# A change to a kernel

A Trainium2 kernel in raw Bass. Each change is traced through the code before it is run; then its result is given, and at the end why.

## The inputs

From the reference program:

~~~python
kernel_name = 'mk_xattn_seq_d4_seqx_r8_4e1169'
~~~

The reference program's inputs, by name, type and shape:

~~~text
x: float32 [2, 256, 128]
ctx_1024: float32 [2, 512, 128]
itok_BxS2_4_31999: int32 [2, 512]
ctxb_2048x64: float32 [2, 512, 64]
mask_BxS2_bf1: bool [2, 512]
L0_xattn_qkv_w: float32 [384, 128]
L0_xattn_qkv_b: float32 [384]
L0_xattn_self_out_w: float32 [128, 128]
L0_xattn_self_out_b: float32 [128]
L0_xattn_q_w: float32 [128, 128]
L0_xattn_q_b: float32 [128]
L0_xattn_kv_w: float32 [256, 128]
L0_xattn_kv_b: float32 [256]
L0_xattn_cross_out_w: float32 [128, 128]
L0_xattn_cross_out_b: float32 [128]
L0_xattn_w12: float32 [1024, 128]
L0_xattn_b12: float32 [1024]
L0_xattn_w3: float32 [128, 512]
L0_xattn_b3: float32 [128]
L0_xattn_ln1_g: float32 [128]
L0_xattn_ln1_b: float32 [128]
L0_xattn_ln2_g: float32 [128]
L0_xattn_ln2_b: float32 [128]
L0_xattn_ln3_g: float32 [128]
L0_xattn_ln3_b: float32 [128]
L1_xattn_A: float32 [64, 64]
L1_xattn_Bmat: float32 [128, 64]
L1_xattn_Cmat: float32 [64, 128]
L1_xattn_W_in: float32 [128, 128]
L1_xattn_b_in: float32 [128]
L1_xattn_W_qkv: float32 [384, 128]
L1_xattn_b_qkv: float32 [384]
L1_xattn_W_o: float32 [128, 128]
L1_xattn_b_o: float32 [128]
L1_xattn_W_prog: float32 [128, 64]
L1_xattn_b_prog: float32 [128]
L1_xattn_g1: float32 [128]
L1_xattn_beta1: float32 [128]
L1_xattn_g2: float32 [128]
L1_xattn_beta2: float32 [128]
L2_xattn_sa_wq: float32 [128, 128]
L2_xattn_sa_bq: float32 [128]
L2_xattn_sa_wk: float32 [128, 128]
L2_xattn_sa_bk: float32 [128]
L2_xattn_sa_wv: float32 [128, 128]
L2_xattn_sa_bv: float32 [128]
L2_xattn_sa_g: float32 [128]
L2_xattn_sa_b: float32 [128]
L2_xattn_ca_wq: float32 [128, 128]
L2_xattn_ca_bq: float32 [128]
L2_xattn_ca_wk: float32 [128, 128]
L2_xattn_ca_bk: float32 [128]
L2_xattn_ca_wv: float32 [128, 128]
L2_xattn_ca_bv: float32 [128]
L2_xattn_ca_g: float32 [128]
L2_xattn_ca_b: float32 [128]
L2_xattn_ffn_w1: float32 [128, 128]
L2_xattn_ffn_b1: float32 [128]
L2_xattn_ffn_w2: float32 [128, 128]
L2_xattn_ffn_b2: float32 [128]
L2_xattn_ffn_g: float32 [128]
L2_xattn_ffn_b: float32 [128]
L3_xattn_Wq: float32 [128, 128]
L3_xattn_Wk: float32 [128, 128]
L3_xattn_Wv: float32 [128, 128]
L3_xattn_Wo: float32 [128, 128]
L3_xattn_g_q: float32 [128]
L3_xattn_g_c: float32 [128]
L3_xattn_g_out: float32 [128]
~~~

## The kernel

This version passes the check below. Parts that the changes do not touch are left out, as marked.

~~~python
from contextlib import ExitStack
import numpy as np
import concourse.bass as bass
from concourse import mybir
ALU = mybir.AluOpType
ACT = mybir.ActivationFunctionType
AX_X = mybir.AxisListType.X
F32 = mybir.dt.float32
BF16 = mybir.dt.bfloat16
U8 = mybir.dt.uint8
B, T, D = 2, 256, 128
S2 = 512
QT = T // 128
S_STATE, P_PROG, F_FF = 64, 64, 512
BIG = 1e30
PARTS = 3
TERM_ROWS = 96
MASK_ROW = 48
TERMS = 6
Q_TERM = [0, 0, 0, 1, 1, 2]
K_TERM = [0, 1, 2, 0, 1, 0]
HEADS = [16, 16, 8, 16, 16, 16]
KEYS = [T, S2, S2, T, S2, S2]
SA0, CA0, CA1, SA2, CA2, CA3 = range(6)
SCALE = [8 ** -0.5, 8 ** -0.5, 0.25, 1.0 / 16.0, 1.0, 8 ** -0.5]
UNITS = [(layer, b) for layer in range(6) for b in range(B)]
W_COLS = {}
# ... lines 28 to 35 left out
W_TOTAL = _at
W_FIRST = W_COLS["o0"][0]
W_NEXT = W_COLS["w12"][0]
ONES_AT = (0, 1, 2, 3, 4, 10)
COLS = ["bq0", "bk0", "bq1", "bk1", "bq2", "bk2", "bq3", "bk3", "bq4", "bk4", "g_ln1", "b_ln1", "g_ln2", "b_ln2",
        "g_x1", "b_x1", "g_x2", "b_x2", "b_in", "g_sa", "b_sa", "g_ca", "b_ca", "b_f1", "g_q", "g_c"] + \
       [f"b12_{i}" for i in range(8)]
COL = {n: i for i, n in enumerate(COLS)}
ROWS = ["bv0", "bo0", "bv1", "bo1", "b3", "bv2", "bo2", "bprog", "bv3", "bv4", "bf2"]
ROW = {n: i for i, n in enumerate(ROWS)}
TOKS = ["g_ln1", "b_ln1", "g_ln2", "b_ln2", "g_ln3", "b_ln3", "g_sa", "b_sa", "g_ca", "b_ca", "g_ffn", "b_ffn", "g_out"]
TOK = {n: i for i, n in enumerate(TOKS)}
def bf16_parts(x):
    parts = []
    x = np.float32(x)
    for _ in range(PARTS):
        p = np.float32((np.array(x, np.float32).view(np.uint32) & np.uint32(0xFFFF0000)).view(np.float32))
        if p != 0:
            parts.append(float(p))
        x = np.float32(x - p)
    return parts
SLOPES = (2.0 ** (-8.0 * np.arange(1, 17, dtype=np.float32) / 16)).astype(np.float32)
SLOPE_PARTS = [(h, p) for h in range(16) for p in bf16_parts(SLOPES[h])]
SLOPE_OF = [[n for n, (hh, _) in enumerate(SLOPE_PARTS) if hh == h] for h in range(16)]
ROOT2 = float(np.sqrt(np.float32(2.0)))
POWERS = [SLOPE_OF[h][0] for h in range(1, 16, 2)]
assert all(len(SLOPE_OF[h]) == 1 for h in range(1, 16, 2)) and all(b - a == POWERS[1] - POWERS[0] for a, b in zip(POWERS, POWERS[1:]))
GROUPS = [(u, g) for u, (layer, _) in enumerate(UNITS) for g in range(HEADS[layer] // 4)]
GROUP_AT = {ug: gi for gi, ug in enumerate(GROUPS)}
STEPS = [(gi, kt) for gi, (u, _) in enumerate(GROUPS) for kt in range(KEYS[UNITS[u][0]] // 128)]
STEP_AT = {s: n for n, s in enumerate(STEPS)}
RING = 3
WARM_UP = (14, 3, 2, 1)
FIRST_BURST = 10
IN_SCAN = [("maskprep",), ("mod1",), ("mod2",), ("flag",), ("pre", 0), ("preT", 0), ("pre", 1), ("preT", 1)] + \
          [x for u in (8, 9) for x in (("kproj", u), ("ksplit", u), ("kload", u), ("vproj", u))] + \
          [("cnorm", 10), ("cT", 10), ("kproj", 10), ("ksplit", 10), ("kload", 10), ("vproj", 10),
           ("cnorm", 11), ("cT", 11), ("kproj", 11), ("ksplit", 11), ("vproj", 11)]
PIECES = {"mod1": 2, "mod2": 2, "flag": 1, "pre": 2, "preT": 2, "kproj": 4, "vproj": 4, "cT": 4}
PIECE_AT = {6 + 4 * n: x for n, x in enumerate((item, i) for item in IN_SCAN for i in range(PIECES.get(item[0], 0)))}
assert max(PIECE_AT) < T - 8
def heads_of(gi):
    u, g = GROUPS[gi]
    if UNITS[u][0] == SA0:
        first = 8 * (g % 2) + g // 2
        return list(range(first, first + 8, 2))
    return list(range(4 * g, 4 * g + 4))
def slots(gi):
    h = heads_of(gi)
    return slice(h[0], h[3] + 1, h[1] - h[0])
def exp_scale(gi):
    return ROOT2 if UNITS[GROUPS[gi][0]][0] == SA0 and heads_of(gi)[0] % 2 == 0 else 1.0
def last_step(u):
    return max(n for n, (gi, _) in enumerate(STEPS) if GROUPS[gi][0] == u) + 1
def tiles(gi):
    n = S2 // KEYS[UNITS[GROUPS[gi][0]][0]]
    return [(qt, j, n) for qt in range(QT) for j in range(0, 4, n)]
def chain(u):
    layer = UNITS[u][0]
# ... lines 95 to 111 left out
def layer_of(item):
    return UNITS[item[1]][0]
def parts(item):
    kind, layer = item[0], UNITS[GROUPS[item[1]][0]][0] if item[0] in ("scores", "shift", "finish") else None
    if kind == "scores":
        last = item[2] == len(tiles(item[1])) - 1
# ... lines 118 to 146 left out
def needs():
    n = {}
    def line(items, *first):
        before = list(first)
        for item in items:
            n.setdefault(item, []).extend(before)
            before = [item]
    last_group = lambda u: GROUP_AT[(u, HEADS[UNITS[u][0]] // 4 - 1)]
    last_values = lambda u: ("values", last_step(u) - 1)
    for gi, (u, g) in enumerate(GROUPS):
        layer, b = UNITS[u]
# ... lines 158 to 160 left out
        for kt in range(KEYS[layer] // 128):
# ... lines 162 to 168 left out
        gi, kt = STEPS[s]
# ... lines 170 to 175 left out
    for u, (layer, b) in enumerate(UNITS):
# ... lines 177 to 194 left out
    for item, what in ((("kload", 0), "k0"), (("qload", 1), "q1"), (("kload", 1), "k1"), (("kload", 4), "late")):
# ... lines 196 to 207 left out
        line([("vproj", u)], ("vclear", u))
    for b in range(B):
        line([("kload", 2 + b)], ("kclear", b))
    order = [0, 1, 2, 3, 4, 5, 6, 7]
    source = {6: [("xT", 0)], 7: [("xT", 1)], 4: [("cT", 4)], 5: [("cT", 5)]}
    for i, u in enumerate(order):
        line([("kproj", u), *([] if UNITS[u][0] in (SA0, SA2) else [("krest", u)]), ("ksplit", u), ("kload", u)], *source.get(u, []), *([("ksplit", order[i - 1])] if i else []))
        line([("vproj", u)], *source.get(u, []))
    line([("kload", 5)], last_values(0))
    line([("kload", 11)], ("scan",), last_values(7))
    contexts = [4, 5]
    line([("ctxstats",)], ("kproj", 1))
    for i, u in enumerate(contexts):
        line([("cnorm", u), ("cT", u)], ("ctxstats",))
        if i:
            line([("cnorm", u)], ("cT", contexts[i - 1]))
            line([("cT", u)], ("kproj", contexts[i - 1]), ("vproj", contexts[i - 1]))
    for f in range(4):
        line([("glu", 3, f)], ("ffout", 2))
    line([("relu", 9)], ("ffout", 8))
    line([("win", 4)], ("ffout", 3))
    line([("win", 5)], ("uproj", 4))
    line([("oproj", 5), ("warm", 0), ("nT", 5, "a"), ("warm", 1), ("win", 5), ("warm", 2), ("uproj", 5), ("warm", 3), ("scan",)])
    line([("scan",)], ("uproj", 4), ("uproj", 5), ("finish", last_group(5)), ("vproj", 5), ("kload", 5), last_values(1))
    for b in range(B):
        line([("xT", b), ("qproj", 2 * SA2 + b), ("qsplit", 2 * SA2 + b), ("qload", 2 * SA2 + b)], ("scan",))
        line([("ssm", b)], ("xT", b), ("shift", GROUP_AT[(6, 0)]))
# ... lines 235 to 237 left out
    for kind in ("qproj", "kproj", "vproj"):
        line([(kind, 7)], ("shift", GROUP_AT[(6, 0)]))
    return n
def last_values_of(gi):
    return ("values", STEP_AT[(gi, KEYS[UNITS[GROUPS[gi][0]][0]] // 128 - 1)])
IN_RING = {"scores", "shift", "finish", "attnT", "oproj", "nT", "qproj", "kproj", "vproj", "glu", "ffout", "relu",
           "win", "uproj", "ssm", "xT", "cT", "mod1", "mod2", "flag", "pre", "preT"}
FIRST = {"inputs": 3.0, "step": 0.03, "values": -0.6, "shift": 1.24, "finish": 0.5, "drain": 0.5, "triangle": -0.6, "scores": 0.0}
CHAIN_FIRST, EXTRA_FIRST = 0.51, -0.45
AHEAD = 3
IDLE = 0.3
LEAD = 4
HOP = 0.25
def schedule():
    need = needs()
    done, free, ring, uses, out = {}, {}, [0.0] * RING, 0, []
    extra = {k for k in need if k[0] in ("kproj", "krest", "ksplit", "kload", "vproj", "cnorm", "cT", "ctxstats")
             and (len(k) == 1 or UNITS[k[1]][0] not in (SA0, SA2))}
    left = dict(need)
    at_group = 0
# ... lines 258 to 260 left out
        for item, before in left.items():
# ... lines 262 to 300 left out
        _, item, marks, t = best
        kind = item[0]
        for engine, end in marks:
            free[engine] = end
        if kind in IN_RING:
# ... lines 306 to 328 left out
SCHED = schedule()
BANK = {}
# ... lines 331 to 337 left out
IN_CHAIN = {"stats", "pow", "norm", "tokd", "zadd", "outmul"}
CHAIN = {}
# ... lines 340 to 345 left out
SIDE = {}
# ... lines 347 to 352 left out
KSPLITS = [i[1] for i in SCHED if i[0] == "ksplit"]
KRESTS = [i[1] for i in SCHED if i[0] == "krest"]
CNORMS = [i[1] for i in SCHED if i[0] == "cnorm"]
NORM_COLS = {(SA0, "a"): ("g_ln1", "b_ln1"), (CA0, "a"): ("g_ln2", "b_ln2"), (CA0, "c"): ("g_x1", "b_x1"),
             (CA1, "a"): ("g_x2", "b_x2"), (SA2, "a"): ("g_sa", "b_sa"), (CA2, "a"): ("g_ca", "b_ca"),
             (CA2, "c"): ("g_q", None)}
NORM_TOKS = {(SA0, "a"): ("g_ln1", "b_ln1"), (CA0, "a"): ("g_ln2", "b_ln2"), (CA0, "b"): ("g_ln3", "b_ln3"),
             (SA2, "a"): ("g_sa", "b_sa"), (CA2, "a"): ("g_ca", "b_ca"), (CA2, "b"): ("g_ffn", "b_ffn")}
RMS = {(CA2, "c"), (CA3, "a")}
FROM_X = {(CA0, "c"), (CA1, "a"), (CA2, "c")}
EPS = {True: 1e-6, False: 1e-5}
def build_program(nc, x_tok, x_t, ctx_tok, ctx_t, probs, mask, w, cols, rows, toks, ident, dist, slopes, tri, ones, out):
    with ExitStack() as stack:
        def sb(name, shape, dt=F32):
            return stack.enter_context(nc.sbuf_tensor(name, shape, dt))
        def sem(name):
            return stack.enter_context(nc.semaphore(name))
        w_sb = sb("w_sb", [128, W_TOTAL])
        col_sb = sb("col_sb", [128, len(COLS)])
        row_sb = sb("row_sb", [1, len(ROWS), 128])
        tok_sb = sb("tok_sb", [128, len(TOKS), 128])
        id_sb = sb("id_sb", [128, 128])
# ... lines 375 to 377 left out
        ones_row = sb("ones_row", [1, 128])
        inv_col = sb("inv_col", [128, 1])
# ... lines 380 to 382 left out
        probs_sb = sb("probs_sb", [128, B, 4, P_PROG])
        mask_sb = sb("mask_sb", [1, B, S2], U8)
        flag_row = sb("flag_row", [1, B])
        flag = sb("flag", [128, B])
        pmean = sb("pmean", [P_PROG, B])
        modrow = sb("modrow", [1, B, 128])
# ... lines 389 to 403 left out
        X = [sb(f"X{b}", [128, QT, D]) for b in range(B)]
# ... lines 405 to 407 left out
        XT = [sb(f"XT{b}", [128, T]) for b in range(B)]
# ... lines 409 to 415 left out
        kf = sb("kf", [128, S2])
        kp = [sb(f"kp{i}", [128, PARTS, S2], BF16) for i in range(2)]
# ... lines 418 to 428 left out
        cn = sb("cn", [128, 4, 128])
        cT = sb("cT", [128, S2])
        hT = sb("hT", [128, 4, T])
        mrow = w_sb[0:1, 0:B * S2 // 2].bitcast(BF16).rearrange("p (b t) -> p b t", b=B)
        UT = w_sb[0:S_STATE, 1024:1024 + T * B].rearrange("p (t b) -> p t b", b=B)
        G = w_sb[0:S_STATE, 1536:1536 + T * B].rearrange("p (t b) -> p t b", b=B)
        kp_self = [w_sb[:, at:at + PARTS * T // 2].bitcast(BF16).rearrange("p (n t) -> p n t", n=PARTS) for at in (W_COLS["q1"][0], W_COLS["w3"][0])]
        spare = sb("spare", [128, 1])
        ring = [stack.enter_context(nc.psum_tensor(f"ring{k}", [128, 512], F32)) for k in range(RING)]
        st_ps = [stack.enter_context(nc.psum_tensor(f"st_ps{i}", [128, 1024], F32)) for i in range(2)]
        o_ps = stack.enter_context(nc.psum_tensor("o_ps", [128, 512], F32))
        scan_ps = st_ps[0][0:S_STATE, 0:512]
        z_dram = {u: nc.dram_tensor(f"z_scratch{u}", (16, T, 8), F32).ap() for u in range(12) if UNITS[u][0] in (SA2, CA2)}
# ... lines 442 to 453 left out
        late_cleared = sem("late_cleared")
# ... lines 455 to 468 left out
        keys_split = sem("keys_split")
# ... lines 470 to 474 left out
        values_done = sem("values_done")
# ... lines 476 to 479 left out
        cn_done = sem("cn_done")
        mask_done = sem("mask_done")
# ... lines 482 to 486 left out
        def W(name, k=128):
            at, n = W_COLS[name]
            return w_sb[0:k, at:at + n]
        def C(name):
            return col_sb[:, COL[name]:COL[name] + 1]
        def v_pack(u):
            layer, b = UNITS[u]
            t = (v_self if layer in (SA0, SA2) else v_even if layer in (CA0, CA2) else v_odd)[b]
            return t[:, :].rearrange("p (t h c) -> p t h c", h=HEADS[layer], c=16 if HEADS[layer] == 16 else 32)
        def k_rows(u, first, end):
            layer, b = UNITS[u]
            if layer in (SA0, SA2):
                return k_odd[1][first:end, b * 16 * T:(b + 1) * 16 * T]
            return (k_odd if layer in (CA1, CA3) else k_even)[b][first:end, :]
        def q_rows(u, first, end):
            return q_pack[UNITS[u][1]][first:end, :]
        def head_dim(u):
            return D // HEADS[UNITS[u][0]]
        def q_term(u, n):
            return q_pack[UNITS[u][1]][n:TERMS * head_dim(u):TERMS, :]
        def k_term(u, n):
            layer, b = UNITS[u]
            end = TERMS * head_dim(u)
            if layer in (SA0, SA2):
                return k_odd[1][n:end:TERMS, b * 16 * T:(b + 1) * 16 * T]
            return (k_odd if layer in (CA1, CA3) else k_even)[b][n:end:TERMS, :]
        def claim(e, key):
            k, n = BANK[key]
            if n:
                e.wait_ge(bank_free[k], n)
            return ring[k]
        def filled(e, key):
            k, n = BANK[key]
            e.wait_ge(bank_full[k], n + 1)
            return ring[k]
        def taken(e, key):
            k, n = BANK[key]
            e.wait_ge(bank_free[k], n + 1)
        def full(key):
            return bank_full[BANK[key][0]]
        def free(key):
            return bank_free[BANK[key][0]]
        def key_parts(u):
            return kp_self[UNITS[u][1]] if UNITS[u][0] == SA2 else kp[KSPLITS.index(u) % 2]
        def landings(u):
            return 16 * (TERMS + (u in ONES_AT) + (UNITS[u][0] == CA3))
        def keys_free(e, i):
            if i >= 2 and UNITS[KSPLITS[i]][0] != SA2:
                e.wait_ge(k_landed[KSPLITS[i - 2]], landings(KSPLITS[i - 2]))
        def loaded(e, layer):
            if layer == SA0:
                e.wait_ge(in_first, 64)
            elif layer == CA0:
                e.wait_ge(in_next, 64)
            else:
                e.wait_ge(in_rest, 80)
        def chained(e, key):
            e.wait_ge(chain_s[UNITS[key[1]][1]], CHAIN[key])
        def source_ready(e, u):
            layer, b = UNITS[u]
            if layer == SA0:
                e.wait_ge(in_first, 64)
            elif layer == SA2:
                taken(e, ("xT", b))
            else:
                taken(e, ("nT", u - 2, {CA0: "a", CA1: "c", CA2: "a", CA3: "c"}[layer]))
        def query_source(u):
            layer, b = UNITS[u]
            return xT_in[:, b, :] if layer == SA0 else XT[b][:, :]
        def key_source(e, u):
            layer, b = UNITS[u]
            if layer in (SA0, SA2):
                source_ready(e, u)
                return query_source(u)
            if layer in (CA0, CA2):
                e.wait_ge(in_ctx, 16)
                return ctxT_sb[:, b, :]
            taken(e, ("cT", u))
            return cT[:, :]
# ... lines 566 to 665 left out
        def _(pe):
            pe.wait_ge(consts_set, 2)
            def bias_rows(dst, name, n):
                for i in range(n):
                    pe.matmul(dst[:, i * 128:(i + 1) * 128], ones_row[:, :], row_sb[:, ROW[name], :], start=(i == 0), stop=False, skip_group_check=True)
            def turn(key, src):
                dst = claim(pe, key)
                for qt in range(QT):
                    last = nc.tensor.transpose(dst[:, qt * 128:(qt + 1) * 128], src[:, qt, :], id_sb[:, :])
                last.then_inc(full(key), 1)
# ... lines 676 to 694 left out
            def shift(gi):
                dst = claim(pe, ("shift", gi))
                pe.wait_ge(shift_ready, gi + 1)
                for qt in range(QT):
                    last = nc.tensor.transpose(dst[0:8, qt * 64:(qt + 1) * 64].bitcast(BF16),
                                               shift_p[gi % 2][:, qt, :, :].rearrange("p a h -> p (a h)"), idb_sb[:, :])
                last.then_inc(full(("shift", gi)), 1)
# ... lines 702 to 719 left out
            def values(n):
# ... lines 721 to 747 left out
                else:
                    for j in range(4):
                        last = nc.tensor.matmul(o_ps[32 * j:32 * j + wide, 0:T], v[:, kt, heads_of(gi)[j], :], e[:, j * T:(j + 1) * T],
                                                start=(kt == 0), stop=(kt == last_kt), skip_group_check=True)
                last.then_inc(values_done, 1)
            def keep_clock(n):
                for _ in range(n):
                    nc.tensor.matmul(st_ps[1][:, 0:512], idb_sb[:, :], dist_sb[:, :, :].rearrange("p t k -> p (t k)"), start=True, stop=True)
            def piece(key, i):
                kind, last = key[0], None
                dst = claim(pe, key) if i == 0 else ring[BANK[key][0]]
                if kind == "mod1":
                    for kt in range(4):
                        last = nc.tensor.matmul(dst[0:P_PROG, i:i + 1], probs_sb[:, i, kt, :], inv_col[:, :], start=(kt == 0), stop=(kt == 3))
                elif kind == "mod2":
                    if i == 0:
                        taken(pe, ("mod1",))
                    to = dst[0:1, i * 128:(i + 1) * 128]
                    nc.tensor.matmul(to, ones_row[:, 0:1], row_sb[:, ROW["bprog"], :], start=True, stop=False)
                    last = nc.tensor.matmul(to, pmean[:, i:i + 1], W("prog", P_PROG), start=False, stop=True)
                elif kind == "flag":
                    pe.wait_ge(mask_done, 2)
                    last = nc.tensor.matmul(dst[:, 0:B], ones_row[:, :], flag_row[:, :], start=True, stop=True)
                elif kind == "pre":
                    b = key[1]
                    taken(pe, ("mod2",))
                    to = dst[:, i * 128:(i + 1) * 128]
                    nc.tensor.matmul(to, ones_row[:, :], modrow[:, b, :], start=True, stop=False)
                    last = nc.tensor.matmul(to, UT[:, i * 128:(i + 1) * 128, b], W("cmat", S_STATE), start=False, stop=True)
                elif kind == "preT":
                    taken(pe, ("pre", key[1]))
                    last = nc.tensor.transpose(dst[:, i * 128:(i + 1) * 128], X[key[1]][:, i, :], id_sb[:, :])
                elif kind == "cT":
                    pe.wait_ge(cn_done, CNORMS.index(key[1]) + 1)
                    last = nc.tensor.transpose(dst[:, i * 128:(i + 1) * 128], cn[:, i, :], id_sb[:, :])
                elif kind == "kproj":
                    layer, src = UNITS[key[1]][0], key_source(pe, key[1])
                    last = nc.tensor.matmul(dst[:, i * 128:(i + 1) * 128], W(f"k{layer}"), src[:, i * 128:(i + 1) * 128], start=True, stop=True)
                elif kind == "vproj":
                    layer, src = UNITS[key[1]][0], key_source(pe, key[1])
                    to = dst[:, i * 128:(i + 1) * 128]
                    if layer != CA3:
                        nc.tensor.matmul(to, ones_row[:, :], row_sb[:, ROW[f"bv{layer}"], :], start=True, stop=False)
                    last = nc.tensor.matmul(to, src[:, i * 128:(i + 1) * 128], W(f"v{layer}"), start=(layer == CA3), stop=True)
                if i == PIECES[kind] - 1:
                    last.then_inc(full(key), 1)
            def scan():
                for b in range(B):
                    taken(pe, ("uproj", 2 * CA1 + b))
                pe.wait_ge(exp_done, last_step(2 * CA1 + 1))
                nc.tensor.matmul(scan_ps, W("at", S_STATE), UT[:, :, :].rearrange("p t b -> p (t b)"),
                                 start=True, stop=False, skip_group_check=True).then_inc(scan_pre, 1)
                keep_clock(FIRST_BURST)
                for t in range(2, T):
                    pe.wait_ge(scan_g, t - 1)
                    nc.tensor.matmul(scan_ps[:, (t - 1) * B:t * B], W("at", S_STATE), G[:, t - 1, :], start=False,
                                     stop=(t == T - 1), skip_group_check=True).then_inc(scan_h, 1)
                    if t in PIECE_AT:
                        piece(*PIECE_AT[t])
                    keep_clock(1)
            for item in SCHED:
                kind = item[0]
                if item in IN_SCAN:
# ... lines 811 to 909 left out
                elif kind == "win":
                    u = item[1]
                    taken(pe, ("nT", u, "a"))
                    dst = claim(pe, item)
                    nc.tensor.matmul(dst[:, 0:T], W("win"), XT[UNITS[u][1]][:, :], start=True, stop=True).then_inc(full(item), 1)
                elif kind == "uproj":
                    u = item[1]
                    taken(pe, ("win", u))
                    dst = claim(pe, item)
                    nc.tensor.matmul(dst[0:S_STATE, 0:T], W("bmat"), hT[:, 0, :], start=True, stop=True).then_inc(full(item), 1)
                elif kind == "warm":
                    pe.wait_ge(exp_done, last_step(2 * CA1 + 1))
                    keep_clock(WARM_UP[item[1]])
                elif kind == "scan":
                    scan()
                elif kind == "ssm":
                    b = item[1]
                    dst = claim(pe, item)
                    for qt in range(QT):
                        last = nc.tensor.matmul(dst[:, qt * 128:(qt + 1) * 128], G[:, qt * 128:(qt + 1) * 128, b], W("cmat", S_STATE), start=True, stop=True)
                    last.then_inc(full(item), 1)
        @block.scalar
        def _(act):
            act.dma_start(id_sb[:, :], ident).then_inc(in_ident, 16)
            act.dma_start(row_sb[:, :, :], rows).then_inc(in_first, 16)
            act.dma_start(dist_sb[:, :, :], dist).then_inc(in_const, 16)
            act.dma_start(slope_sb, slopes[:, POWERS[0]:POWERS[-1] + 1:POWERS[1] - POWERS[0], :]).then_inc(in_const, 16)
            act.wait_ge(in_first, 64)
            nc.scalar.activation(half_b[:, :], col_sb[:, COL["b12_0"]:COL["b12_0"] + 4], ACT.Copy, scale=0.5).then_inc(half_set, 1)
            for item in SCHED:
                kind = item[0]
                if item in IN_SCAN:
                    continue
                if kind == "step":
                    n = item[1]
                    act.wait_ge(st_full, n + 1)
                    if n >= 3:
                        act.wait_ge(values_done, n - 2)
                    nc.scalar.activation(probs_e[n % 3][:, :], st_ps[n % 2][:, :], ACT.Exp, scale=exp_scale(STEPS[n][0])).then_inc(exp_done, 1)
                elif kind == "drain":
                    gi = item[1]
# ... lines 951 to 1006 left out
                elif item == ("kload", 0):
                    act.wait_ge(cleared["k0"], 1)
                    act.dma_start(k_rows(0, TERM_ROWS, TERM_ROWS + 2), ones[:, 0:16 * T]).then_inc(k_landed[0], 16)
                    for part in range(PARTS):
                        if part < 2:
                            act.wait_ge(k_parts[0], part + 1)
                        else:
                            act.wait_ge(keys_split, KSPLITS.index(0) + 1)
                        for n in range(TERMS):
                            if K_TERM[n] == part:
                                act.dma_start(k_term(0, n).rearrange("p (h t) -> p h t", t=T), kp[KSPLITS.index(0) % 2][:, part, 0:T]).then_inc(k_landed[0], 16)
                elif kind == "krest":
                    u = item[1]
                    n, i = KEYS[UNITS[u][0]], KSPLITS.index(u)
                    act.wait_ge(keys_rest, KRESTS.index(u) + 1)
                    nc.scalar.activation(kp[i % 2][:, 1, 0:n], kf[:, 0:n], ACT.Copy).then_inc(keys_second, 1)
                elif kind == "vproj":
                    u = item[1]
                    layer, b = UNITS[u]
                    hd, nkt = head_dim(u), KEYS[layer] // 128
                    src = filled(act, item)
                    if u < 6:
                        act.wait_ge(values_cleared, u + 1)
                    if layer == SA2:
                        act.wait_ge(values_done, last_step(2 * SA0 + b))
                    nc.scalar.activation(v_pack(u)[:, :, :, 0:hd], src[:, 0:nkt * 128].rearrange("p (t h d) -> p t h d", t=nkt, d=hd),
                                         ACT.Copy).then_inc(free(item), 1)
                elif kind == "glu":
                    u, f = item[1], item[2]
                    b = UNITS[u][1]
# ... lines 1037 to 1039 left out
                    act.wait_ge(half_set, 1)
                    nc.scalar.activation(glu_t[b][f % 2][:, :], src[:, 0:T], ACT.Tanh, scale=0.5, bias=half_b[:, f:f + 1]).then_inc(gate_done, 1)
                elif kind == "relu":
                    src = filled(act, item)
                    nc.scalar.activation(hT[:, 0, :], src[:, 0:T], ACT.Relu, bias=C("b_f1")).then_inc(free(item), 1)
                elif item == ("warm", 0):
                    nc.scalar.activation(spare[:, :], col_sb[:, 0:1], ACT.Silu)
                elif kind == "win":
                    src = filled(act, item)
                    nc.scalar.activation(hT[:, 0, :], src[:, 0:T], ACT.Identity, bias=C("b_in")).then_inc(free(item), 1)
                elif kind == "uproj":
                    src = filled(act, item)
                    nc.scalar.activation(UT[:, :, UNITS[item[1]][1]], src[0:S_STATE, 0:T], ACT.Copy).then_inc(free(item), 1)
                elif kind == "scan":
                    act.wait_ge(scan_pre, 1)
                    for t in range(1, T):
                        if t >= 2:
                            act.wait_ge(scan_h, t - 1)
                        nc.scalar.activation(G[:, t, :], scan_ps[:, (t - 1) * B:t * B], ACT.Silu).then_inc(scan_g, 1)
                    nc.scalar.activation(spare[:, :], col_sb[:, 0:1], ACT.Exp)
        @block.vector
        def _(dve):
            steps = [0]
            def own(ins):
                steps[0] += 1
                ins.then_inc(dve_step, 1)
            def after_own():
                dve.wait_ge(dve_step, steps[0])
# ... lines 1068 to 1080 left out
            def residual(u):
                b = UNITS[u][1]
                done = [SIDE[i] for i in SCHED[:SCHED.index(("oproj", u) if ("oproj", u) in BANK else ("zadd", u))] if i[0] == "tok" and UNITS[i[1]][1] == b]
                if done:
                    dve.wait_ge(side_s[b], max(done))
                else:
                    dve.wait_ge(in_next, 64)
            for item in SCHED:
# ... lines 1089 to 1190 left out
                elif kind == "qproj":
# ... lines 1192 to 1198 left out
                    scale = q_scale[:, :] if layer == SA0 else SCALE[layer]
                    nc.vector.tensor_scalar(qp[b][:, 0, :], src[:, 0:T], bias, scale, ALU.add, ALU.mult).then_inc(q_parts[b], 1)
                    nc.vector.tensor_scalar(qf[b][:, :], src[:, 0:T], bias, scale, ALU.add, ALU.mult).then_inc(free(item), 1)
                elif kind == "qsplit":
                    u = item[1]
# ... lines 1204 to 1212 left out
                        nc.vector.tensor_copy(qp[b][:, 1, :], qr[b][:, :]).then_inc(q_parts[b], 1)
                    dve.wait_ge(q_parts[b], at + 2)
                    nc.vector.tensor_tensor(qp[b][:, 2, :], qr[b][:, :], qp[b][:, 1, :], ALU.subtract).then_inc(q_parts[b], 1)
                elif kind == "kproj" and item in IN_SCAN:
                    u = item[1]
                    layer, i = UNITS[u][0], KSPLITS.index(u)
                    src = filled(dve, item)
                    if i:
                        dve.wait_ge(keys_split, i)
                    keys_free(dve, i)
                    bias = C(f"bk{layer}") if layer != CA3 else 0.0
                    nc.vector.tensor_scalar(kp[i % 2][:, 0, :], src[:, :], bias, None, ALU.add)
                    nc.vector.tensor_scalar(kf[:, :], src[:, :], bias, None, ALU.add).then_inc(free(item), 1)
                elif kind == "vproj" and item in IN_SCAN:
                    u = item[1]
                    layer, b = UNITS[u]
                    src = filled(dve, item)
                    dve.wait_ge(values_done, last_step({CA2: 2 * CA0, CA3: 2 * CA1}[layer] + b))
                    if layer == CA3:
                        dve.wait_ge(late_cleared, 4)
                        taken(dve, ("flag",))
                    scale = flag[:, b:b + 1] if layer == CA3 else 1.0
                    nc.vector.tensor_scalar(v_pack(u)[:, :, :, 0:head_dim(u)], src[:, :].rearrange("p (t h d) -> p t h d", t=4, d=head_dim(u)),
                                            scale, None, ALU.mult).then_inc(free(item), 1)
                elif kind == "cT" and item in IN_SCAN:
                    src = filled(dve, item)
                    nc.vector.tensor_scalar(cT[:, :], src[:, :], C("g_c"), None, ALU.mult).then_inc(free(item), 1)
                elif kind == "mod1":
                    src = filled(dve, item)
                    nc.vector.tensor_copy(pmean[:, :], src[0:P_PROG, 0:B]).then_inc(free(item), 1)
                elif kind == "mod2":
                    src = filled(dve, item)
                    nc.vector.tensor_copy(modrow[:, :, :], src[0:1, 0:B * 128].rearrange("p (b d) -> p b d", b=B)).then_inc(free(item), 1)
                elif kind == "flag":
                    src = filled(dve, item)
                    nc.vector.tensor_copy(flag[:, :], src[:, 0:B]).then_inc(free(item), 1)
                elif kind == "preT":
                    src = filled(dve, item)
                    nc.vector.tensor_copy(XT[item[1]][:, :], src[:, 0:T]).then_inc(free(item), 1)
                elif kind == "xT":
                    src = filled(dve, item)
                    nc.vector.tensor_tensor(XT[item[1]][:, :], src[:, 0:T], XT[item[1]][:, :], ALU.add).then_inc(free(item), 1)
                elif kind == "ksplit" and (UNITS[item[1]][0] in (SA0, SA2) or item in IN_SCAN):
                    u = item[1]
                    n, i = KEYS[UNITS[u][0]], KSPLITS.index(u)
                    p = key_parts(u)
# ... lines 1259 to 1261 left out
                    if UNITS[u][0] in (SA0, SA2):
                        b = UNITS[u][1]
                        nc.vector.tensor_tensor(p[:, 1, 0:n], kf[:, 0:n], kf[:, 0:n], ALU.max).then_inc(k_parts[b], 1)
                        dve.wait_ge(k_parts[b], 2 if UNITS[u][0] == SA0 else 4)
                    else:
                        own(nc.vector.tensor_copy(p[:, 1, 0:n], kf[:, 0:n]))
                        after_own()
                    nc.vector.tensor_tensor(p[:, 2, 0:n], kf[:, 0:n], p[:, 1, 0:n], ALU.subtract).then_inc(keys_split, 1)
                elif kind == "glu":
                    u, f = item[1], item[2]
                    b = UNITS[u][1]
                    dve.wait_ge(gate_done, GLUS.index(item) + 1)
                    src = filled(dve, item)
                    own(nc.vector.tensor_scalar(glu_a[b][:, :], src[:, 0:T], C(f"b12_{f}"), 0.5, ALU.add, ALU.mult))
# ... lines 1276 to 1301 left out
        def _(pool):
            steps = [0]
            def own(ins):
                steps[0] += 1
                ins.then_inc(pool_step, 1)
                pool.wait_ge(pool_step, steps[0])
            own(nc.gpsimd.memset(half[:, :], -0.5))
            for item in SCHED:
# ... lines 1310 to 1340 left out
                elif kind == "krest":
                    u = item[1]
                    n, i = KEYS[UNITS[u][0]], KSPLITS.index(u)
                    taken(pool, ("kproj", u))
                    nc.gpsimd.tensor_tensor(kf[:, 0:n], kf[:, 0:n], kp[i % 2][:, 0, 0:n], ALU.subtract).then_inc(keys_rest, 1)
                    pool.wait_ge(keys_rest, KRESTS.index(u) + 1)
                elif kind == "ksplit" and UNITS[item[1]][0] not in (SA0, SA2) and item not in IN_SCAN:
                    u = item[1]
                    n, i = KEYS[UNITS[u][0]], KSPLITS.index(u)
                    pool.wait_ge(keys_second, KRESTS.index(u) + 1)
                    nc.gpsimd.tensor_tensor(kp[i % 2][:, 2, 0:n], kf[:, 0:n], kp[i % 2][:, 1, 0:n], ALU.subtract).then_inc(keys_split, 1)
                    pool.wait_ge(keys_split, i + 1)
                elif kind == "triangle":
                    n = item[1]
                    gi, kt = STEPS[n]
                    pool.wait_ge(exp_done, n + 1)
                    if n - 2 in MASKED_AT:
                        pool.wait_ge(values_done, n - 1)
                    src = probs_e[n % 3][:, :].rearrange("p (j t) -> p j t", j=4)[:, :, kt * 128:(kt + 1) * 128]
                    nc.gpsimd.tensor_tensor(probs_m[n % 2][:, :, :], src, tri_sb[:, :].unsqueeze(1).broadcast_to([128, 4, 128]), ALU.mult).then_inc(masked, 1)
                    pool.wait_ge(masked, MASKED_AT[n] + 1)
                elif kind == "ctxstats":
# ... lines 1363 to 1404 left out
GLUS = [i for i in SCHED if i[0] == "glu"]
MASKED_AT = {n: i for i, n in enumerate(it[1] for it in SCHED if it[0] == "triangle")}
def kernel(**inputs):
# ... lines 1408 to 1413 left out
    def pad(m):
        return np.concatenate([m, np.zeros((128 - m.shape[0], m.shape[1]), m.dtype)], 0) if m.shape[0] < 128 else m
# ... lines 1416 to 1461 left out
    args = [nc.dram_tensor(k, v.shape, mybir.dt.from_np(v.dtype), kind="ExternalInput").ap() for k, v in arrays.items()]
    out = nc.dram_tensor("out_dram", (B, T, D), F32, kind="ExternalOutput").ap()
# ... lines 1464 to 1467 left out
~~~

## The check

Each version is built for the chip and then run in the instruction-level simulator with its race detector on. The run must end, and the outputs must be finite and agree with the reference within bounds. A version can fail by a data race, a semaphore race, a deadlock, NaN or inf, wrong values, a read of memory that it has not written, or a refusal by the build. The simulator fills memory that was never written with NaN and refuses most reads of bytes that still belong to an earlier tile.

## Change 1, to the kernel above

~~~diff
--- before.py
+++ after.py
@@ -67,12 +67,9 @@
 RING = 3
 WARM_UP = (14, 3, 2, 1)
 FIRST_BURST = 10
-IN_SCAN = [("maskprep",), ("mod1",), ("mod2",), ("flag",), ("pre", 0), ("preT", 0), ("pre", 1), ("preT", 1)] + \
-          [x for u in (8, 9) for x in (("kproj", u), ("ksplit", u), ("kload", u), ("vproj", u))] + \
-          [("cnorm", 10), ("cT", 10), ("kproj", 10), ("ksplit", 10), ("kload", 10), ("vproj", 10),
-           ("cnorm", 11), ("cT", 11), ("kproj", 11), ("ksplit", 11), ("vproj", 11)]
-PIECES = {"mod1": 2, "mod2": 2, "flag": 1, "pre": 2, "preT": 2, "kproj": 4, "vproj": 4, "cT": 4}
-PIECE_AT = {6 + 4 * n: x for n, x in enumerate((item, i) for item in IN_SCAN for i in range(PIECES.get(item[0], 0)))}
+IN_SCAN = [("pre", 0), ("preT", 0), ("pre", 1), ("preT", 1)]
+PIECES = {"pre": 2, "preT": 2}
+PIECE_AT = {12 + 4 * n: x for n, x in enumerate((item, i) for item in IN_SCAN for i in range(PIECES[item[0]]))}
 assert max(PIECE_AT) < T - 8
 def heads_of(gi):
     u, g = GROUPS[gi]
@@ -208,27 +205,36 @@
         line([("vproj", u)], ("vclear", u))
     for b in range(B):
         line([("kload", 2 + b)], ("kclear", b))
-    order = [0, 1, 2, 3, 4, 5, 6, 7]
-    source = {6: [("xT", 0)], 7: [("xT", 1)], 4: [("cT", 4)], 5: [("cT", 5)]}
+    order = [0, 1, 2, 3, 4, 5, 8, 9, 6, 7, 10, 11]
+    source = {6: [("xT", 0)], 7: [("xT", 1)], 4: [("cT", 4)], 5: [("cT", 5)], 10: [("cT", 10)], 11: [("cT", 11)]}
     for i, u in enumerate(order):
         line([("kproj", u), *([] if UNITS[u][0] in (SA0, SA2) else [("krest", u)]), ("ksplit", u), ("kload", u)], *source.get(u, []), *([("ksplit", order[i - 1])] if i else []))
         line([("vproj", u)], *source.get(u, []))
     line([("kload", 5)], last_values(0))
-    line([("kload", 11)], ("scan",), last_values(7))
-    contexts = [4, 5]
+    for b in range(B):
+        line([("kload", 2 * CA2 + b)], last_values(2 * CA0 + b))
+        line([("vproj", 2 * SA2 + b)], ("mod1",))
+        line([("vproj", 2 * CA2 + b)], last_values(2 * CA0 + b))
+        line([("vproj", 2 * CA3 + b)], ("flag",))
+    line([("kload", 10)], ("maskprep",))
+    line([("kload", 11)], ("maskprep",), last_values(7))
+    contexts = [4, 5, 10, 11]
     line([("ctxstats",)], ("kproj", 1))
     for i, u in enumerate(contexts):
         line([("cnorm", u), ("cT", u)], ("ctxstats",))
         if i:
             line([("cnorm", u)], ("cT", contexts[i - 1]))
             line([("cT", u)], ("kproj", contexts[i - 1]), ("vproj", contexts[i - 1]))
+    line([("mod1",), ("mod2",)], last_values(1))
+    line([("maskprep",), ("flag",)], ("oproj", 1))
     for f in range(4):
         line([("glu", 3, f)], ("ffout", 2))
     line([("relu", 9)], ("ffout", 8))
     line([("win", 4)], ("ffout", 3))
     line([("win", 5)], ("uproj", 4))
     line([("oproj", 5), ("warm", 0), ("nT", 5, "a"), ("warm", 1), ("win", 5), ("warm", 2), ("uproj", 5), ("warm", 3), ("scan",)])
-    line([("scan",)], ("uproj", 4), ("uproj", 5), ("finish", last_group(5)), ("vproj", 5), ("kload", 5), last_values(1))
+    line([("scan",)], ("uproj", 4), ("uproj", 5), ("finish", last_group(5)), ("mod2",), ("vproj", 9), ("kload", 9))
+    line([("cnorm", 10)], ("scan",))
     for b in range(B):
         line([("xT", b), ("qproj", 2 * SA2 + b), ("qsplit", 2 * SA2 + b), ("qload", 2 * SA2 + b)], ("scan",))
         line([("ssm", b)], ("xT", b), ("shift", GROUP_AT[(6, 0)]))
@@ -251,7 +257,7 @@
 def schedule():
     need = needs()
     done, free, ring, uses, out = {}, {}, [0.0] * RING, 0, []
-    extra = {k for k in need if k[0] in ("kproj", "krest", "ksplit", "kload", "vproj", "cnorm", "cT", "ctxstats")
+    extra = {k for k in need if k[0] in ("kproj", "krest", "ksplit", "kload", "vproj", "cnorm", "cT", "ctxstats", "mod1", "mod2", "maskprep", "flag")
              and (len(k) == 1 or UNITS[k[1]][0] not in (SA0, SA2))}
     left = dict(need)
     at_group = 0
@@ -756,19 +762,7 @@
             def piece(key, i):
                 kind, last = key[0], None
                 dst = claim(pe, key) if i == 0 else ring[BANK[key][0]]
-                if kind == "mod1":
-                    for kt in range(4):
-                        last = nc.tensor.matmul(dst[0:P_PROG, i:i + 1], probs_sb[:, i, kt, :], inv_col[:, :], start=(kt == 0), stop=(kt == 3))
-                elif kind == "mod2":
-                    if i == 0:
-                        taken(pe, ("mod1",))
-                    to = dst[0:1, i * 128:(i + 1) * 128]
-                    nc.tensor.matmul(to, ones_row[:, 0:1], row_sb[:, ROW["bprog"], :], start=True, stop=False)
-                    last = nc.tensor.matmul(to, pmean[:, i:i + 1], W("prog", P_PROG), start=False, stop=True)
-                elif kind == "flag":
-                    pe.wait_ge(mask_done, 2)
-                    last = nc.tensor.matmul(dst[:, 0:B], ones_row[:, :], flag_row[:, :], start=True, stop=True)
-                elif kind == "pre":
+                if kind == "pre":
                     b = key[1]
                     taken(pe, ("mod2",))
                     to = dst[:, i * 128:(i + 1) * 128]
@@ -777,18 +771,6 @@
                 elif kind == "preT":
                     taken(pe, ("pre", key[1]))
                     last = nc.tensor.transpose(dst[:, i * 128:(i + 1) * 128], X[key[1]][:, i, :], id_sb[:, :])
-                elif kind == "cT":
-                    pe.wait_ge(cn_done, CNORMS.index(key[1]) + 1)
-                    last = nc.tensor.transpose(dst[:, i * 128:(i + 1) * 128], cn[:, i, :], id_sb[:, :])
-                elif kind == "kproj":
-                    layer, src = UNITS[key[1]][0], key_source(pe, key[1])
-                    last = nc.tensor.matmul(dst[:, i * 128:(i + 1) * 128], W(f"k{layer}"), src[:, i * 128:(i + 1) * 128], start=True, stop=True)
-                elif kind == "vproj":
-                    layer, src = UNITS[key[1]][0], key_source(pe, key[1])
-                    to = dst[:, i * 128:(i + 1) * 128]
-                    if layer != CA3:
-                        nc.tensor.matmul(to, ones_row[:, :], row_sb[:, ROW[f"bv{layer}"], :], start=True, stop=False)
-                    last = nc.tensor.matmul(to, src[:, i * 128:(i + 1) * 128], W(f"v{layer}"), start=(layer == CA3), stop=True)
                 if i == PIECES[kind] - 1:
                     last.then_inc(full(key), 1)
             def scan():
@@ -804,7 +786,7 @@
                                      stop=(t == T - 1), skip_group_check=True).then_inc(scan_h, 1)
                     if t in PIECE_AT:
                         piece(*PIECE_AT[t])
-                    keep_clock(1)
+                    keep_clock(2 if t in PIECE_AT else 1)
             for item in SCHED:
                 kind = item[0]
                 if item in IN_SCAN:
@@ -928,6 +910,25 @@
                     for qt in range(QT):
                         last = nc.tensor.matmul(dst[:, qt * 128:(qt + 1) * 128], G[:, qt * 128:(qt + 1) * 128, b], W("cmat", S_STATE), start=True, stop=True)
                     last.then_inc(full(item), 1)
+                elif kind == "mod1":
+                    loaded(pe, CA1)
+                    dst = claim(pe, item)
+                    for b in range(B):
+                        for kt in range(4):
+                            last = nc.tensor.matmul(dst[0:P_PROG, b:b + 1], probs_sb[:, b, kt, :], inv_col[:, :], start=(kt == 0), stop=(kt == 3))
+                    last.then_inc(full(item), 1)
+                elif kind == "mod2":
+                    taken(pe, ("mod1",))
+                    dst = claim(pe, item)
+                    for b in range(B):
+                        to = dst[0:1, b * 128:(b + 1) * 128]
+                        nc.tensor.matmul(to, ones_row[:, 0:1], row_sb[:, ROW["bprog"], :], start=True, stop=False)
+                        last = nc.tensor.matmul(to, pmean[:, b:b + 1], W("prog", P_PROG), start=False, stop=True)
+                    last.then_inc(full(item), 1)
+                elif kind == "flag":
+                    pe.wait_ge(mask_done, 2)
+                    dst = claim(pe, item)
+                    nc.tensor.matmul(dst[:, 0:B], ones_row[:, :], flag_row[:, :], start=True, stop=True).then_inc(full(item), 1)
         @block.scalar
         def _(act):
             act.dma_start(id_sb[:, :], ident).then_inc(in_ident, 16)
@@ -1027,10 +1028,13 @@
                     src = filled(act, item)
                     if u < 6:
                         act.wait_ge(values_cleared, u + 1)
-                    if layer == SA2:
-                        act.wait_ge(values_done, last_step(2 * SA0 + b))
+                    if layer >= SA2:
+                        act.wait_ge(values_done, last_step({SA2: 2 * SA0, CA2: 2 * CA0, CA3: 2 * CA1}[layer] + b))
+                    if layer == CA3:
+                        act.wait_ge(late_cleared, 4)
+                        taken(act, ("flag",))
                     nc.scalar.activation(v_pack(u)[:, :, :, 0:hd], src[:, 0:nkt * 128].rearrange("p (t h d) -> p t h d", t=nkt, d=hd),
-                                         ACT.Copy).then_inc(free(item), 1)
+                                         ACT.Copy, scale=flag[:, b:b + 1] if layer == CA3 else 1.0).then_inc(free(item), 1)
                 elif kind == "glu":
                     u, f = item[1], item[2]
                     b = UNITS[u][1]
@@ -1057,6 +1061,15 @@
                             act.wait_ge(scan_h, t - 1)
                         nc.scalar.activation(G[:, t, :], scan_ps[:, (t - 1) * B:t * B], ACT.Silu).then_inc(scan_g, 1)
                     nc.scalar.activation(spare[:, :], col_sb[:, 0:1], ACT.Exp)
+                elif kind == "mod1":
+                    src = filled(act, item)
+                    nc.scalar.activation(pmean[:, :], src[0:P_PROG, 0:B], ACT.Copy).then_inc(free(item), 1)
+                elif kind == "mod2":
+                    src = filled(act, item)
+                    nc.scalar.activation(modrow[:, :, :], src[0:1, 0:B * 128].rearrange("p (b d) -> p b d", b=B), ACT.Copy).then_inc(free(item), 1)
+                elif kind == "flag":
+                    src = filled(act, item)
+                    nc.scalar.activation(flag[:, :], src[:, 0:B], ACT.Copy).then_inc(free(item), 1)
         @block.vector
         def _(dve):
             steps = [0]
@@ -1213,46 +1226,14 @@
                         nc.vector.tensor_copy(qp[b][:, 1, :], qr[b][:, :]).then_inc(q_parts[b], 1)
                     dve.wait_ge(q_parts[b], at + 2)
                     nc.vector.tensor_tensor(qp[b][:, 2, :], qr[b][:, :], qp[b][:, 1, :], ALU.subtract).then_inc(q_parts[b], 1)
-                elif kind == "kproj" and item in IN_SCAN:
-                    u = item[1]
-                    layer, i = UNITS[u][0], KSPLITS.index(u)
-                    src = filled(dve, item)
-                    if i:
-                        dve.wait_ge(keys_split, i)
-                    keys_free(dve, i)
-                    bias = C(f"bk{layer}") if layer != CA3 else 0.0
-                    nc.vector.tensor_scalar(kp[i % 2][:, 0, :], src[:, :], bias, None, ALU.add)
-                    nc.vector.tensor_scalar(kf[:, :], src[:, :], bias, None, ALU.add).then_inc(free(item), 1)
-                elif kind == "vproj" and item in IN_SCAN:
-                    u = item[1]
-                    layer, b = UNITS[u]
-                    src = filled(dve, item)
-                    dve.wait_ge(values_done, last_step({CA2: 2 * CA0, CA3: 2 * CA1}[layer] + b))
-                    if layer == CA3:
-                        dve.wait_ge(late_cleared, 4)
-                        taken(dve, ("flag",))
-                    scale = flag[:, b:b + 1] if layer == CA3 else 1.0
-                    nc.vector.tensor_scalar(v_pack(u)[:, :, :, 0:head_dim(u)], src[:, :].rearrange("p (t h d) -> p t h d", t=4, d=head_dim(u)),
-                                            scale, None, ALU.mult).then_inc(free(item), 1)
-                elif kind == "cT" and item in IN_SCAN:
-                    src = filled(dve, item)
-                    nc.vector.tensor_scalar(cT[:, :], src[:, :], C("g_c"), None, ALU.mult).then_inc(free(item), 1)
-                elif kind == "mod1":
-                    src = filled(dve, item)
-                    nc.vector.tensor_copy(pmean[:, :], src[0:P_PROG, 0:B]).then_inc(free(item), 1)
-                elif kind == "mod2":
-                    src = filled(dve, item)
-                    nc.vector.tensor_copy(modrow[:, :, :], src[0:1, 0:B * 128].rearrange("p (b d) -> p b d", b=B)).then_inc(free(item), 1)
-                elif kind == "flag":
-                    src = filled(dve, item)
-                    nc.vector.tensor_copy(flag[:, :], src[:, 0:B]).then_inc(free(item), 1)
                 elif kind == "preT":
                     src = filled(dve, item)
                     nc.vector.tensor_copy(XT[item[1]][:, :], src[:, 0:T]).then_inc(free(item), 1)
                 elif kind == "xT":
                     src = filled(dve, item)
+                    taken(dve, ("preT", item[1]))
                     nc.vector.tensor_tensor(XT[item[1]][:, :], src[:, 0:T], XT[item[1]][:, :], ALU.add).then_inc(free(item), 1)
-                elif kind == "ksplit" and (UNITS[item[1]][0] in (SA0, SA2) or item in IN_SCAN):
+                elif kind == "ksplit" and UNITS[item[1]][0] in (SA0, SA2):
                     u = item[1]
                     n, i = KEYS[UNITS[u][0]], KSPLITS.index(u)
                     p = key_parts(u)
@@ -1344,7 +1325,7 @@
                     taken(pool, ("kproj", u))
                     nc.gpsimd.tensor_tensor(kf[:, 0:n], kf[:, 0:n], kp[i % 2][:, 0, 0:n], ALU.subtract).then_inc(keys_rest, 1)
                     pool.wait_ge(keys_rest, KRESTS.index(u) + 1)
-                elif kind == "ksplit" and UNITS[item[1]][0] not in (SA0, SA2) and item not in IN_SCAN:
+                elif kind == "ksplit" and UNITS[item[1]][0] not in (SA0, SA2):
                     u = item[1]
                     n, i = KEYS[UNITS[u][0]], KSPLITS.index(u)
                     pool.wait_ge(keys_second, KRESTS.index(u) + 1)
~~~

### Trace

1. The diff in order.
- `IN_SCAN`, `PIECES`, `PIECE_AT`: only pre/preT stay in the scan, as 8 pieces at t = 12, 16, ..., 40.
- `needs()`: key order becomes 0..5, 8, 9, 6, 7, 10, 11. There are new edges for units 8 to 11, mod1, mod2, maskprep, flag and scan, and `cnorm 10` follows the scan.
- `schedule()`: more kinds count as extra.
- `piece` loses mod1, mod2, flag, cT, kproj and vproj. `keep_clock` is 2 at piece steps (`st_ps[1]`).
- PE gains the items mod1, mod2 and flag (ring banks).
- ACT: vproj takes units 8 to 11 with new waits and a `flag` scale. It also evicts mod1, mod2 and flag into `pmean`, `modrow` and `flag`.
- DVE: the in-scan evictions of kproj, vproj, cT, mod1, mod2 and flag are removed. `xT` gains a wait on preT. ksplit on DVE is only for SA0 and SA2.
- Pool: ksplit covers every cross unit (`kp`, `kf`).

2. Pieces. Four items of two pieces give n = 0..7. First trip t = 12 is (pre 0, 0); a middle trip t = 24 is (preT 0, 1); last t = 40 is (preT 1, 1). The assertion 40 < 248 holds. Every remaining kind is a key in `PIECES`. The first `pre` piece has `taken(pe, ("mod2",))`, and mod2 is now ahead of the scan through `line([("scan",)], ..., ("mod2",), ...)`. `pre` reads UT for all t, which was written by uproj and is not changed by the scan. `preT` waits for `pre` to be taken. No hang appears among these waits.

3. Extra clock matmuls. Does `keep_clock` touch live data? `scan()` begins with `pe.wait_ge(exp_done, last_step(2 * CA1 + 1))`, so the exps of units up to 5 have read `st_ps[1]`. The scan state is in `st_ps[0]`. These are different PSUM tensors. The count of 2 adds only time.

4. mod1 and mod2. PE: `loaded(pe, CA1)` waits for `in_rest` 80, then `claim`. Eight matmuls write columns 0 and 1, each group of four closed before the next begins. `start` of column 1 clears bits of the bank but not data, and column 0 is complete, so its values stay. ACT `filled` waits for the bank, copies 64 x 2 fp32 to `pmean` and increments `free`. mod2 waits on `taken(("mod1",))`, so `pmean` is written before PE reads it. For mod2, each batch closes its pair before the next starts. ACT may read PSUM and write SBUF. `modrow` is ordered before `pre` by `taken`. Shapes 1 x 256 to 1 x 2 x 128 agree.

5. flag. PE waits for `mask_done` 2, then claims and writes `dst[:, 0:2]`. ACT copies to `flag`. The vproj for CA3 uses `taken(act, ("flag",))` before the per-partition scale, so the [128,1] operand is complete even on its own engine. Is the wait for flag ever ahead of flag in ACT order? `line([("vproj", 2 * CA3 + b)], ("flag",))` closes that. The body of maskprep is not printed, so its own waits and its overlay `mrow` on `w_sb[0:1, 0:512]` are left open. The new edge places it behind `("oproj", 1)`.

6. ACT vproj. For unit 8 it waits for `values_done` at the last step of unit 2, for unit 9 unit 3, for unit 10 unit 4, for unit 11 unit 5; unit 6 waits for unit 0 as before. Each names the previous user of the same v buffer and batch. CA3 also waits for `late_cleared` 4. Units 8 and 9 lie before the scan, where units 2 and 3 must have finished; the added `last_values(2 * CA0 + b)` edges put them first. The WAR on v_pack is closed.

7. cT. Units 10 and 11 now use the ordinary item. Edges put cT 10 behind kproj 5 and vproj 5, and cT 11 behind kproj 10 and vproj 10. The reader waits with `taken(e, ("cT", u))`. The ordinary branch that writes `cT` is not printed.

8. DVE xT reads `XT[b]`, written by preT; the added `taken(dve, ("preT", item[1]))` waits for that completion. preT precedes xT through the scan, so no deadlock.

9. Key ring. The edges on ksplit force KSPLITS = [0, 1, 2, 3, 4, 5, 8, 9, 6, 7, 10, 11]. Buffers by `kp[KSPLITS.index(u) % 2]`, except SA2, which takes `kp_self`:
- i = 4 unit 4 kp[0]; i = 5 unit 5 kp[1];
- i = 6 unit 8 kp[0]; i = 7 unit 9 kp[1];
- i = 8 unit 6 and i = 9 unit 7 in kp_self;
- i = 10 unit 10 kp[0]; i = 11 unit 11 kp[1].

The guard is `e.wait_ge(k_landed[KSPLITS[i - 2]], landings(KSPLITS[i - 2]))`. For i = 6 it is `k_landed[4]`, at 16 * 6 = 96 (16 more with an `ONES_AT` load; unit 4 is in it, so 112). That is the right owner. For i = 10 it is `k_landed[6]`, whose DMAs read `kp_self`. The last readers of kp[0] are unit 8's DMAs, counted on `k_landed[8]`. For i = 11 it is `k_landed[7]`, while kp[1] is read by unit 9's DMAs.

10. Did the former order have this? There, units 8 to 11 were split inside the scan and 6, 7 behind xT, so 10 was at i = 8 and waited for `k_landed[8]`, the true owner. The new order breaks the "two back" rule.

11. Is the order supplied elsewhere? `keys_split` counts show that kp[0] of unit 8 was written, not that the loads have read it. `scan` needs `("kload", 9)`, an item order that speaks of issue only. Unit 6's loads may be issued after unit 8's, but the Trainium skill (DMA: Bandwidth & Descriptors) states that completion is not FIFO per issuing engine, and that only the full 16 means all data landed. PE must wait for `k_landed[8]` before the scores of unit 8, so a kproj 10 placed after those scores would inherit an order. Its needs are cT 10, `ksplit 7` and the scan; nothing printed ties it to unit 8's scores, which stand behind all of SA2's scores and the nT of unit 6. As an extra item it probably fills SA2's gaps. The lines in `schedule()` that place it, and the body that evicts it, are not printed, so this remains probable, not certain.

12. Does kload 10 have a further hazard? It writes `k_odd[0]`, last read by unit 4, finished before the scan. Unit 11 writes `k_odd[1]` and has the `last_values(7)` edge. `kload 8` writes `k_even[0]`, behind `last_values(2)`. The `kf` buffer is shared serially: the ksplit to kproj edges and `keys_split` cover it, and kf is not a DMA source in the printed load.

13. Weighing. The changed pieces, PSUM groups, ACT evictions and value buffers close. The open place is the write of kp[0] and kp[1] for units 10 and 11 against the loads of units 8 and 9, whose only printed guard names units 6 and 7. The forecast is a data race on `kp`, with the unprinted schedule placement, or a checker that accepts same-queue DMA order, as the way it could still pass.

Verdict before the run: it fails with a data race (chance of passing: 42 in 100).

### Result

The version passed the check.

## Why change 1 passed

A near version failed with a data race:

~~~text
RaceCondition: Single-core race (core 0)
READ(XT1) without proper synchronization with prior op WRITE(XT1) which is DVE instruction #405, but this READ is only synchronized with DVE instructions through #404.
Prior Instruction I-6806 : DVE TensorCopy wait:S[bank_full1]>=78 out=[dt.float32@XT1_set:[[256, 128], [1, 256]]] in=[dt.float32@ring1_set:[[512, 128], [1, 256]]]  update:S[bank_free1]++1
Current Instruction I-6810 : DVE TensorTensor wait:S[bank_full0]>=79 out=[dt.float32@XT1_set:[[256, 128], [1, 256]]] in=[dt.float32@ring0_set:[[512, 128], [1, 256]], dt.float32@XT1_set:[[256, 128], [1, 256]]] op=AluOpType.add  update:S[bank_free0]++1
~~~

From that version to this one:

~~~diff
--- before.py
+++ after.py
@@ -1232,4 +1232,5 @@
                 elif kind == "xT":
                     src = filled(dve, item)
+                    taken(dve, ("preT", item[1]))
                     nc.vector.tensor_tensor(XT[item[1]][:, :], src[:, 0:T], XT[item[1]][:, :], ALU.add).then_inc(free(item), 1)
                 elif kind == "ksplit" and UNITS[item[1]][0] in (SA0, SA2):
~~~

The easiest place to break is the DVE read-after-write on `XT[b]`. `preT` writes it with `tensor_copy`, and `xT` later adds to it on the same engine. `src = filled(dve, item)` only waits for PE to fill the xT bank, and issue order on DVE does not make the earlier write visible. The Trainium skill (VectorE: DVE Perf Modes) says the DRAIN does not make such a read safe.

The near version lacks `taken(dve, ("preT", item[1]))`. Its message shows I-6810 waiting only for `bank_full0` >= 79 and reading XT1, while I-6806 wrote XT1 as DVE #405 and the wait covers DVE only through #404. I-6806 increments `bank_free1`, and the added line waits on the preT bank's `bank_free` at n + 1, so it waits for that very write. The deciding rule comes from the message and the skill page.

In the original kernel the in-scan kproj of later units had `dve.wait_ge(keys_split, i)`. For unit 9 that waits for a DVE ksplit of unit 8, issued after both preT copies, which likely covered them. The change removes those evictions, and the added wait replaces that cover.

The printed edges place preT in the scan and xT behind the scan, so the wait closes no cycle.

The trace in hindsight. Steps 9 to 11 led to the wrong forecast. The index count is right: unit 10 at i = 10 is guarded by `k_landed[6]`, while unit 8 used `kp[0]`. Step 11 then took "nothing printed ties it to unit 8's scores" as probable evidence of a race, although the placement, the eviction and most load code are unprinted. It also stated PE's wait on `k_landed[8]` as fact without a printed line. The run reports no such race; which wait or order covers it is not shown, and the pass settles nothing about the chip.

Step 8 reached the deciding wait but closed it in one sentence. It did not ask why the change added it. Removing `dve.wait_ge(keys_split, i)` from in-scan kproj took away later DVE completion waits, and the removed block shows that. The final step should have named `XT[b]` as the riskiest read and `taken(dve, ("preT", item[1]))` as its closure.

To carry over. When work is moved off DVE, list the completion waits that went with it and check each remaining DVE read of an earlier DVE write for a wait that covers that write, such as one on its own increment; the wait for PE's bank fill did not cover `XT1` here.
